# A change to a kernel

A Trainium2 kernel in raw Bass. Each change is traced through the code before it is run; then its result is given, and at the end why.

## The inputs

From the reference program:

~~~python
kernel_name = 'mk_prb_d1_jaxref_r8_9b9305'
~~~

The reference program's inputs, by name, type and shape:

~~~text
L0_attn_X: float32 [2, 1024, 256]
L0_attn_W_in: float32 [768, 256]
L0_attn_b_in: float32 [768]
L0_attn_W_out: float32 [256, 256]
L0_attn_b_out: float32 [256]
L0_ffn_gate_w: float32 [64, 256]
L0_ffn_gate_up_proj: float32 [64, 256, 192]
L0_ffn_down_proj: float32 [64, 96, 256]
L0_ffn_shared_gate_w: float32 [192, 256]
L0_ffn_shared_up_w: float32 [192, 256]
L0_ffn_shared_down_w: float32 [256, 192]
~~~

## The kernel

This version passes the check below. Parts that the changes do not touch are left out, as marked.

~~~python
from contextlib import ExitStack
import concourse.bass as bass
from concourse import mybir
F32 = mybir.dt.float32
F32R = mybir.dt.float32r
U32 = mybir.dt.uint32
I32 = mybir.dt.int32
ALU = mybir.AluOpType
ACT = mybir.ActivationFunctionType
AX_X = mybir.AxisListType.X
P = 128
D = 256
KD = D // P
T = 2048
NT = T // P
NG = 4
TG = NT // NG
GT = TG * P
SEQ_TILES = NT // 2
ROT = D // 2
E = 64
TOPK = 6
CAP = 64
I = 96
SI = 2 * I
NP = E // 2
NW = 3
ROW = D + E
# ... lines 29 to 31 left out
GATE0 = SH0 + 2 * SI
WCOLS = GATE0 + E
EPS = 1e-5
# ... lines 35 to 45 stand in the diff
B_H = 1
B_EO = 2
B_HT = 3
B_QK = (4, 5)
B_V = 6
B_A = 7
B_SH = (4, 5, 6)
B_SHD = 7
# ... lines 54 to 69 stand in the diff
          cos_t, sin_t, out, rows, sums):
# ... lines 71 to 83 stand in the diff
        def sb(name, shape, dt=F32):
            return ctx.enter_context(nc.sbuf_tensor(name, shape, dt))
        def sem(name):
            return ctx.enter_context(nc.semaphore(name))
        x = sb("x", [P, NT, D])
        scores = sb("scores", [P, NT, E])
# ... lines 90 to 102 left out
        ident = sb("ident", [P, P])
        ones = sb("ones", [P, P], F32R)
        bias_hl = sb("bias_hl", [P, QKV + D], F32R)
        cos = sb("cos", [P, SEQ_TILES, ROT])
        sin = sb("sin", [P, SEQ_TILES, ROT])
        stats = sb("stats", [P, NT, 6])
        mv = sb("mv", [P, NT, 2])
        var = sb("var", [P, NT])
        rstd = sb("rstd", [P, NT])
        minus_half = sb("minus_half", [P, TG])
        kconst_i = sb("kconst_i", [P, NT], I32)
        kconst = sb("kconst", [P, NT])
# ... lines 115 to 124 left out
        cand = sb("cand", [P, CAP])
        other = sb("other", [E, CAP])
        slots = sb("slots", [E, 2, CAP])
# ... lines 128 to 136 left out
        rot_q = sb("rot_q", [P, 2, ROT])
        rot_k = sb("rot_k", [P, 2, ROT])
# ... lines 139 to 154 left out
        hid = sb("hid", [P, I])
# ... lines 156 to 162 left out
        key = woA[:, :, :, :].rearrange("p s k d -> p (s k d)").rearrange("p (j h e) -> p j h e", h=2, e=E)
        keyT = eo[:, :, :].rearrange("p r d -> p (r d)")
        ps = ctx.enter_context(nc.psum_tensor("ps", [P, 8, 512], F32))
        x_in = [sem(f"x_in{g}") for g in range(NG)]
# ... lines 167 to 175 left out
        vconst_ok = sem("vconst_ok")
# ... lines 177 to 181 left out
        resid_ok = sem("resid_ok")
        chunk_ok = sem("chunk_ok")
        hi_ok = sem("hi_ok")
        lo_ok = sem("lo_ok")
# ... lines 186 to 191 left out
        scores_ok = sem("scores_ok")
        xn_out = [sem(f"xn_out{g}") for g in range(NG)]
        scores_out = sem("scores_out")
# ... lines 195 to 197 left out
        qkv_copied = sem("qkv_copied")
        v_copied = sem("v_copied")
        qrot_ok = sem("qrot_ok")
        kv_ok = sem("kv_ok")
# ... lines 202 to 212 left out
        shd_ok = sem("shd_ok")
        shadd_ok = sem("shadd_ok")
# ... lines 215 to 219 left out
        gu_in = [sem(f"gu_in{r}") for r in range(NW)]
        dn_in = [sem(f"dn_in{r}") for r in range(NW)]
# ... lines 222 to 233 left out
        sum_in = [sem(f"sum_in{g}") for g in range(NT // PART)]
# ... lines 235 to 238 left out
        def tiles(g):
            return range(TG * g, TG * g + TG)
        def logits(t):
            j = t % TG
            return ps[:, B_LOGITS[t // TG % 2], E * j:E * j + E]
        def w_cols(n):
            return slice(2 * P * n, min(2 * P * n + 2 * P, GATE0))
        def rotate(eng, done, a, tmp, c, s):
            pairs = a[:, 0:ROT].rearrange("p (h two) -> p h two", two=2)
            done(eng.tensor_tensor(tmp[:, 0, :], a[:, 0:ROT], c, ALU.mult))
# ... lines 249 to 262 stand in the diff
            for g in range(NG):
                sp.dma_start(x[:, TG * g:TG * g + TG, :], x_d[:, TG * g:TG * g + TG, :]).then_inc(x_in[g], 16)
            sp.dma_start(w_raw[:, 0:6, :], W_in.rearrange("(n p) d -> p n d", p=P)).then_inc(win_in, 16)
            for b, n in ((b_in, 0), (b_out, QKV)):
                for r in (0, 32):
                    sp.dma_start(bias[r:r + 1, n:n + b.shape[0]], b.rearrange("(a n) -> a n", a=1)).then_inc(bias_in, 16)
            def weights(i):
                if i >= NW:
                    sp.wait_ge(up_ok, i - NW + 1)
                sp.dma_start(gu[:, i % NW, :, :, :],
                             gate_up[2 * i:2 * i + 2].rearrange("e (p k) n -> p e k n", k=KD)).then_inc(gu_in[i % NW], 16)
                if i >= NW:
                    sp.wait_ge(down_ok, i - NW + 1)
                sp.dma_start(dn[:, i % NW, :, :], down[2 * i:2 * i + 2].rearrange("e i d -> i e d")).then_inc(dn_in[i % NW], 16)
            sums_p = sums.rearrange("(p n) d -> p n d", p=P)
            share = 2 * SUMROWS // P // 3
            for g in range(NG):
                sp.wait_ge(xn_ok, TG * g + TG)
                sp.dma_start(rows_d[:, TG * g:TG * g + TG, 0:D], xn[:, TG * g:TG * g + TG, :]).then_inc(xn_out[g], 16)
                if g == 0:
                    sp.dma_start(cos[:, :, :], cos_t.rearrange("(n p) d -> p n d", p=P)).then_inc(table_in, 16)
                    sp.dma_start(sin[:, :, :], sin_t.rearrange("(n p) d -> p n d", p=P)).then_inc(table_in, 16)
                elif g == 1:
                    sp.dma_start(w_raw[:, 8, :], sh_gate[0:P, :]).then_inc(sh_in, 16)
                    sp.dma_start(w_raw[0:SI - P, 9, :], sh_gate[P:SI, :]).then_inc(sh_in, 16)
                    sp.dma_start(w_raw[SI - P:P, 9, :], sh_up[P:SI, :]).then_inc(sh_in, 16)
                    sp.dma_start(w_raw[:, 10, :], sh_up[0:P, :]).then_inc(sh_in, 16)
# ... lines 290 to 303 stand in the diff
            sums_d = sums.rearrange("(s r) d -> s r d", s=2)
            for n in range(NT // PART):
                part = slice(PART * P * n, PART * P * n + PART * P)
                sp.dma_start(q[:, PART * n:PART * n + PART, :],
                             sums_d[0, part, :].rearrange("(n p) d -> p n d", p=P)).then_inc(sum_in[n], 16)
                if n >= 4:
                    sp.wait_ge(total_ok, n - 3)
                sp.dma_start(w_raw[:, PART * (n % 4):PART * (n % 4) + PART, :],
                             sums_d[1, part, :].rearrange("(n p) d -> p n d", p=P)).then_inc(sum_in[n], 16)
            sp.wait_ge(out_done, 16 * NT // PART)
        @block.gpsimd
        def _(pool):
            steps = [0]
            def done(ins):
                steps[0] += 1
                ins.then_inc(gstep, 1)
                pool.wait_ge(gstep, steps[0])
            done(pool.memset(ident[:, :], 0.0))
            pool.affine_select(out=ident[:, :], in_=ident[:, :], compare_op=ALU.not_equal, fill=1.0, base=0,
                               pattern=[[-1, P]], channel_multiplier=1).then_inc(ident_ok, 1)
            pool.wait_ge(ident_ok, 1)
            done(pool.memset(minus_half[:, :], -0.5))
            done(pool.memset(base[0:P // 2, :], float(T)))
            done(pool.memset(base[P // 2:P, :], float(T + SUMROWS)))
            done(pool.iota(kconst_i[:, :], pattern=[[-P, NT]], base=T, channel_multiplier=-1))
            done(pool.iota(cpart_i[0:P // 2, :], pattern=[[0, 1]], base=0, channel_multiplier=1))
            pool.iota(cpart_i[P // 2:P, :], pattern=[[0, 1]], base=0, channel_multiplier=1).then_inc(iota_ok, 1)
            pool.wait_ge(iota_ok, 1)
            def rstds(g):
                pool.wait_ge(var_ok, g + 1)
                s = slice(TG * g, TG * g + TG)
                pool.tensor_tensor(rstd[:, s], var[:, s], minus_half[:, :], ALU.pow).then_inc(rstd_ok, 1)
            def residual(g):
                pool.wait_ge(xn_ok, TG * g + TG)
                s = slice(TG * g, TG * g + TG)
                pool.tensor_tensor(x[:, s, :], x[:, s, :], xn[:, s, :], ALU.add).then_inc(resid_ok, 1)
            def group_scores(g):
                pool.wait_ge(exp_ok, TG * g + TG)
                pool.wait_ge(einv_ok, g + 1)
                s = slice(TG * g, TG * g + TG)
                pool.tensor_tensor(scores[:, s, :], expo[:, g % 2, :, :],
                                   einv[:, s].unsqueeze(2).to_broadcast([P, TG, E]), ALU.mult).then_inc(scores_ok, 1)
            def weight_low(n, c):
                pool.wait_ge(hi_ok, number[c] + 1)
# ... lines 348 to 353 left out
                else:
                    st = stage.rearrange("p (k m) -> p k m", k=2)
                    done(pool.tensor_tensor(sdT_lo[:, 0, :], st[:, 0, :], sdT_hi[:, 0, :].bitcast(F32), ALU.subtract))
                    pool.tensor_tensor(sdT_lo[0:SI - P, 1, :], st[0:SI - P, 1, :],
                                       sdT_hi[0:SI - P, 1, :].bitcast(F32), ALU.subtract).then_inc(wlo_ok, 1)
            def inverse_norm(t):
                pool.wait_ge(qkv_copied, t + 1)
                done(pool.tensor_scalar(ssm[:, t:t + 1], ss[:, t:t + 1], 1e-24, None, ALU.max))
                pool.tensor_tensor(rnorm[:, t:t + 1], ssm[:, t:t + 1], minus_half[:, 0:1], ALU.pow).then_inc(rnorm_ok, 1)
            n_low = 0
            for g in range(NG):
                rstds(g)
# ... lines 366 to 372 stand in the diff
                    n_low += 1
                elif c[0] == "qkv":
# ... lines 375 to 382 stand in the diff
                    pool.wait_ge(wsl_ok, 2 * (i - 3))
                pool.indirect_dma_start(gx[:, i % 4, :], None, rows[:, :],
                                        bass.IndirectOffsetOnAxis(ap=from_row[:, i:i + 1], axis=0),
                                        bounds_check=T - 1, oob_is_err=False).then_inc(gx_in[i % 4], 16)
            pool.wait_ge(index_ok, 1)
            for g in range(NG):
                pool.wait_ge(xn_out[g], 16)
# ... lines 390 to 408 stand in the diff
            def qkv_copy(t):
                act.wait_ge(qkv_ok, t + 1)
                bank = ps[:, B_QK[t % 2], :]
                act.wait_ge(xn_out[t // TG], 16)
                act.wait_ge(resid_ok, t // TG + 1)
                act.activation(q[:, t, :], bank[:, 0:D], ACT.Copy)
                if t >= 3:
                    act.wait_ge(kv_ok, t - 2)
                act.activation(k[:, t % 3, :], bank[:, D:2 * D], ACT.Copy)
                act.activation(v[:, t % 3, :], ps[:, B_V, 0:D], ACT.Copy).then_inc(v_copied, 1)
                if t:
                    act.wait_ge(qkv_copied, t)
                act.activation(ksq[:, :], bank[:, D:2 * D], ACT.Square,
                               accum_out=ss[:, t:t + 1]).then_inc(qkv_copied, 1)
            n_low = 0
# ... lines 424 to 430 stand in the diff
                                   ACT.Copy).then_inc(hi_ok, 1)
                elif c[0] == "x":
                    g, kd = c[1] // 2, c[1] % 2
                    act.activation(xT_hi[:, kd, GT * g:GT * g + GT], bank, ACT.Copy).then_inc(hi_ok, 1)
                elif c[0] == "w":
# ... lines 436 to 439 left out
                    act.activation(w_stage[:, n_low % 2, 0:KD * m], bank[:, 0:KD * m], ACT.Copy)
                    act.activation(wT_hi[:, :, cols], bank[:, 0:KD * m].rearrange("p (k m) -> p k m", k=KD),
                                   ACT.Copy).then_inc(hi_ok, 1)
                    n_low += 1
                elif c[0] == "sd":
                    act.wait_ge(wlo_ok, n_low - 1)
                    b2 = bank.rearrange("p (k m) -> p k m", k=2)
# ... lines 447 to 450 left out
                    act.activation(sdT_hi[0:SI - P, 1, :], b2[0:SI - P, 1, :], ACT.Copy).then_inc(hi_ok, 1)
                    n_low += 1
                elif c[0] == "wo":
# ... lines 454 to 460 stand in the diff
                    for j in range(TG):
                        t = TG * g + j
# ... lines 463 to 469 stand in the diff
                if i >= 2:
                    act.wait_ge(up_ok, i - 1)
                act.activation(gxT[:, i % 2, :, :], ps[:, B_GXT, 0:D].rearrange("p (k c) -> p k c", k=KD),
                               ACT.Copy).then_inc(gxT_ok, 1)
            def silu(i):
# ... lines 475 to 477 left out
                act.activation(sg[:, :], ps[:, B_H, 0:I], ACT.Silu).then_inc(sg_ok, 1)
# ... lines 479 to 481 left out
            for i in range(NP):
                if i + 2 < NP:
# ... lines 484 to 487 left out
                act.activation(hidT[:, :], ps[0:I, B_HT, 0:P], ACT.Copy).then_inc(hidT_ok, 1)
                if i + 1 < NP:
                    silu(i + 1)
# ... lines 491 to 497 stand in the diff
                            act.wait_ge(shid_ok, 2 * g)
                        act.activation(sh_sg[:, 0, :], ps[:, B_SH[0], :], ACT.Silu).then_inc(silu_ok, 1)
                        act.activation(sh_sg[0:SI - P, 1, :], ps[0:SI - P, B_SH[1], :], ACT.Silu).then_inc(silu_ok, 1)
                        act.wait_ge(shid_ok, 2 * g + 1)
                        if g:
                            act.wait_ge(shd_ok, 2 * g)
# ... lines 504 to 506 left out
                    elif f[0] == "qt":
# ... lines 508 to 511 left out
                        act.activation(qT_hi[:, t % 2, :, :], ps[:, B_QT[t % 2], 0:D].rearrange("p (k c) -> p k c", k=KD),
                                       ACT.Copy).then_inc(qhi_ok, 1)
            for n in range(NT // PART):
                act.wait_ge(total_ok, n + 1)
                act.dma_start(out_d[:, PART * n:PART * n + PART, :], x[:, PART * n:PART * n + PART, :]).then_inc(out_done, 16)
            act.wait_ge(out_done, 16 * NT // PART)
# ... lines 518 to 520 left out
        def _(pe):
            def a_sum(t):
                pe.wait_ge(kv_ok, t + 1)
                pe.wait_ge(rnorm_ok, t + 1)
                for h in range(KD):
                    mm = pe.matmul(ps[:, B_A, 2 * (t // SEQ_TILES) + h:2 * (t // SEQ_TILES) + h + 1],
                                   kv[:, t % 3, P * h:P * h + P], rnorm[:, t:t + 1],
                                   start=(t == 0 and h == 0), stop=(t == NT - 1), skip_group_check=True)
                mm.then_inc(a_ok, 1)
            def project(t):
                if t == 0:
                    pe.wait_ge(wlo_ok, 3)
                    pe.wait_ge(hi_ok, number[("w", 2)] + 1)
                    pe.wait_ge(bias_ok, 1)
                if t >= 2:
                    pe.wait_ge(qkv_copied, t - 1)
                for o, cols in ((ps[:, B_QK[t % 2], :], slice(0, 2 * D)), (ps[:, B_V, 0:D], slice(2 * D, 3 * D))):
                    if t and cols.start:
                        pe.wait_ge(v_copied, t)
                    mms = [(ones[:, :], bias_hl[:, cols])]
                    mms += [(a[:, kd, P * t:P * t + P], b[:, kd, cols])
                            for kd in range(KD) for a, b in passes(xT_hi, xT_lo, wT_hi, wT_lo)]
                    for m, (a, b) in enumerate(mms):
                        mm = pe.matmul(o, a, b, start=(m == 0), stop=(m == len(mms) - 1))
                mm.then_inc(qkv_ok, 1)
# ... lines 546 to 559 stand in the diff
                    tr.then_inc(chunk_ok, 1)
                elif c[0] == "x":
                    g, kd = c[1] // 2, c[1] % 2
                    for j, t in enumerate(tiles(g)):
                        pe.wait_ge(xn_ok, t + 1)
                        tr = pe.transpose(bank[:, P * j:P * j + P], xn[:, t, P * kd:P * kd + P], ident[:, :])
                    tr.then_inc(chunk_ok, 1)
                elif c[0] == "w":
                    pe.wait_ge(*((win_in, 16) if c[1] < 3 else (sh_in, 64)))
                    blocks = (w_cols(c[1]).stop - w_cols(c[1]).start) // P
                    for b in range(blocks):
                        for kd in range(KD):
                            src = 2 * c[1] + b if c[1] < 3 else 2 * c[1] + b + 2
                            at = P * (blocks * kd + b)
                            tr = pe.transpose(bank[:, at:at + P], w_raw[:, src, P * kd:P * kd + P], ident[:, :])
                    tr.then_inc(chunk_ok, 1)
                elif c[0] == "sd":
                    pe.wait_ge(sd_in, 16)
                    for b in range(2):
                        pe.transpose(bank[:, P * b:P * b + P], sd_raw[:, b, 0:P], ident[:, :])
                        tr = pe.transpose(bank[0:SI - P, D + P * b:D + P * b + P], sd_raw[:, b, P:SI], ident[:, :])
                    tr.then_inc(chunk_ok, 1)
                elif c[0] == "wo":
                    pe.wait_ge(wout_in, 16)
                    for kd in range(KD):
                        for b in range(2):
                            at = P * (2 * kd + b)
                            tr = pe.transpose(bank[:, at:at + P], w_raw[:, 6 + b, P * kd:P * kd + P], ident[:, :])
                    tr.then_inc(chunk_ok, 1)
                elif c[0] == "key":
                    pe.wait_ge(marked_ok, NG)
                    for j in range(4):
                        tr = pe.transpose(bank[:, P * j:P * j + P],
                                          key[:, 4 * c[1] + j, :, :].rearrange("p h e -> p (h e)"), ident[:, :])
                    tr.then_inc(chunk_ok, 1)
                elif c[0] == "logits":
                    g = c[1]
                    n = number[("x", 2 * g + 1)]
                    pe.wait_ge(hi_ok, n + 1)
                    pe.wait_ge(lo_ok, lows(n + 1))
                    if g >= 2:
                        pe.wait_ge(shifted_ok, TG * (g - 1))
                    for t in tiles(g):
                        o = logits(t)
                        mms = [(a[:, kd, P * t:P * t + P], b[:, kd, GATE0:WCOLS])
                               for kd in range(KD) for a, b in passes(xT_hi, xT_lo, wT_hi, wT_lo)]
# ... lines 606 to 612 stand in the diff
                         ident[0:E, 0:E]).then_inc(slotsT_ok, 1)
            def gx_transposes(i):
                pe.wait_ge(gx_in[i % 4], 16 * (i // 4 + 1))
                if i:
                    pe.wait_ge(gxT_ok, i)
                for kd in range(KD):
                    tr = pe.transpose(ps[:, B_GXT, 0:D][:, P * kd:P * kd + P], gx[:, i % 4, kd:D:KD], ident[:, :])
                tr.then_inc(gtr_ok, 1)
            def shared_up(g, b):
                if g and b == 0:
                    pe.wait_ge(shid_ok, 2 * g)
                cols = slice(SH0 + P * b, SH0 + P * b + P)
                mms = [(w[:, kd, cols], xx[:, kd, GT * g:GT * g + GT])
                       for kd in range(KD) for w, xx in passes(wT_hi, wT_lo, xT_hi, xT_lo)]
                for m, (a, r) in enumerate(mms):
                    mm = pe.matmul(ps[:, B_SH[b], :], a, r, start=(m == 0), stop=(m == len(mms) - 1))
                mm.then_inc(shup_ok, 1)
            def shared_down(t2):
                g = t2 // 2
                pe.wait_ge(shhi_ok, 2 * g + 2)
                pe.wait_ge(shlo_ok, 2 * g + 2)
                if t2:
                    pe.wait_ge(shadd_ok, t2)
                else:
                    pe.wait_ge(woa_ok, 2)
                for half in range(2):
                    j = 2 * (t2 % 2) + half
                    mms = [(a[0:n, kt, P * j:P * j + P], b[0:n, kt, :])
                           for kt, n in ((0, P), (1, SI - P)) for a, b in passes(sh_hi, sh_lo, sdT_hi, sdT_lo)]
                    for m, (a, b) in enumerate(mms):
                        mm = pe.matmul(ps[:, B_SHD, D * half:D * half + D], a, b, start=(m == 0), stop=(m == len(mms) - 1))
                mm.then_inc(shd_ok, 1)
            def q_transposes(t):
                pe.wait_ge(qrot_ok, t + 1)
                pe.wait_ge(shid_ok, 2 * NG)
                if t >= 2:
                    pe.wait_ge(qhi_ok, t - 1)
                    pe.wait_ge(qlo_ok, t - 1)
                for kd in range(KD):
                    tr = pe.transpose(ps[:, B_QT[t % 2], 0:D][:, P * kd:P * kd + P], q[:, t, P * kd:P * kd + P], ident[:, :])
                tr.then_inc(qt_ok, 1)
            def dense(t):
                pe.wait_ge(qlo_ok, t + 1)
                if t == 0:
                    pe.wait_ge(shadd_ok, NT // 2)
                if t >= 2:
                    pe.wait_ge(dadd_ok, t - 1)
                s = t // SEQ_TILES
                mms = [(ones[:, :], bias_hl[:, QKV:QKV + D])]
                mms += [(a[:, t % 2, kd, :], b[:, s, kd, :])
                        for kd in range(KD) for a, b in passes(qT_hi, qT_lo, woA_hi, woA_lo)]
                for m, (a, b) in enumerate(mms):
                    mm = pe.matmul(ps[:, B_OUT[t % 2], 0:D], a, b, start=(m == 0), stop=(m == len(mms) - 1))
                mm.then_inc(dense_ok, 1)
            pe.wait_ge(hi_ok, len(chunks))
            pe.wait_ge(index_ok, 1)
            def up(i):
                pe.wait_ge(gxT_ok, i + 1)
                pe.wait_ge(gu_in[i % NW], 16 * (i // NW + 1))
                if i:
                    pe.wait_ge(hid_ok, i)
                for kd in range(KD):
                    for e in range(2):
                        mm = pe.matmul(ps[CAP * e:CAP * e + CAP, B_H, 0:2 * I], gxT[:, i % 2, kd, CAP * e:CAP * e + CAP],
                                       gu[:, i % NW, e, kd, :], start=(kd == 0), stop=(kd == KD - 1))
                mm.then_inc(up_ok, 1)
            gx_transposes(0)
            up(0)
            gx_transposes(1)
            for i in range(NP):
                if i + 2 < NP:
# ... lines 684 to 687 left out
                pe.transpose(ps[0:I, B_HT, 0:P], hid[:, :], ident[:, :]).then_inc(ht_ok, 1)
                if i + 1 < NP:
                    up(i + 1)
                for f in FILL[i]:
                    if f[0] == "qkv":
                        project(f[1])
                    elif f[0] == "scale":
                        pe.wait_ge(qkv_copied, NT)
                        for t in range(NT - LAG, NT):
                            a_sum(t)
                    elif f[0] == "up":
                        shared_up(f[1], f[2])
                    elif f[0] == "down":
                        shared_down(f[1])
                    elif f[0] == "qt":
# ... lines 703 to 705 left out
                if i == NP - 1:
                    dense(NT - 1)
                pe.wait_ge(hidT_ok, i + 1)
                pe.wait_ge(dn_in[i % NW], 16 * (i // NW + 1))
                if i:
                    pe.wait_ge(eo_ok, i)
                for e in range(2):
                    mm = pe.matmul(ps[CAP * e:CAP * e + CAP, B_EO, 0:D], hidT[:, CAP * e:CAP * e + CAP],
                                   dn[:, i % NW, e, :], start=True, stop=True)
                mm.then_inc(down_ok, 1)
        @block.vector
        def _(dve):
            steps = [0]
            def step(ins):
                steps[0] += 1
                ins.then_inc(vstep, 1)
                return steps[0]
            def done(ins):
                dve.wait_ge(vstep, step(ins))
            def layer_stats(g):
                dve.wait_ge(x_in[g], 16)
                for t in tiles(g):
                    n = step(dve.bn_stats(stats[:, t, :], x[:, t, :]))
                dve.wait_ge(vstep, n)
                for t in tiles(g):
                    n = step(dve.bn_aggr(mv[:, t, :], stats[:, t, :]))
                dve.wait_ge(vstep, n)
                dve.tensor_scalar(var[:, TG * g:TG * g + TG], mv[:, TG * g:TG * g + TG, 1], EPS, None,
                                  ALU.add).then_inc(var_ok, 1)
            def normalise(g):
                dve.wait_ge(rstd_ok, g + 1)
                for t in tiles(g):
                    dve.tensor_scalar(xn[:, t, :], x[:, t, :], mv[:, t, 0:1], rstd[:, t:t + 1],
# ... lines 739 to 745 stand in the diff
                                      wT_hi[:, :, GATE0:WCOLS].bitcast(F32), ALU.subtract).then_inc(lo_ok, 1)
                else:
                    g, kd = c[1] // 2, c[1] % 2
                    s = slice(GT * g, GT * g + GT)
                    dve.tensor_tensor(xT_lo[:, kd, s], bank, xT_hi[:, kd, s].bitcast(F32), ALU.subtract).then_inc(lo_ok, 1)
            def choose(g):
                dve.wait_ge(logits_ok, g + 1)
                for t in tiles(g):
                    n = step(dve.max(best[:, t, :], logits(t)))
                dve.wait_ge(vstep, n)
                if g >= 2:
                    dve.wait_ge(exp_ok, TG * (g - 1))
                for j, t in enumerate(tiles(g)):
                    dve.tensor_scalar(shifted[:, g % 2, j, 0:E], logits(t), best[:, t, 0:1], LOWEST,
                                      ALU.subtract, ALU.max).then_inc(shifted_ok, 1)
                s = slice(TG * g, TG * g + TG)
                done(dve.tensor_tensor(best_sh[:, :, 0:TOPK], best[:, s, 0:TOPK],
                                       best[:, s, 0:1].to_broadcast([P, TG, TOPK]), ALU.subtract))
                done(dve.tensor_scalar(best_sh[:, :, 0:TOPK], best_sh[:, :, 0:TOPK], LOWEST, None, ALU.max))
                dve.wait_ge(shifted_ok, TG * g + TG)
                for j in range(TG):
                    n = step(dve.match_replace(marked[:, j, :], best_sh[:, j, :], shifted[:, g % 2, j, :], CHOSEN))
                dve.wait_ge(vstep, n)
                j0 = TG * g % SEQ_TILES
                dve.scalar_tensor_tensor(out=key[:, j0:j0 + TG, g // 2, :], in0=marked[:, :, 0:E], scalar=CHOSEN,
                                         in1=kconst[:, s].unsqueeze(2).to_broadcast([P, TG, E]),
                                         op0=ALU.is_equal, op1=ALU.mult).then_inc(marked_ok, 1)
                dve.wait_ge(marked_ok, g + 1)
                dve.wait_ge(exp_ok, TG * g + TG)
                dve.reciprocal(einv[:, s], esum[:, s]).then_inc(einv_ok, 1)
            dve.memset(zeros[:, :], 0.0).then_inc(vconst_ok, 1)
            n = step(dve.memset(shifted[:, :, :, E:E + 2], PADDED))
            n = step(dve.memset(best_sh[:, :, TOPK:8], PADDED))
            n = step(dve.memset(bias_hl[:, :].bitcast(F32), 0.0))
            n = step(dve.memset(ones[:, :].bitcast(F32), 1.0))
            dve.wait_ge(iota_ok, 1)
            n = step(dve.tensor_copy(kconst[:, :], kconst_i[:, :]))
            n = step(dve.tensor_copy(cpart[:, :], cpart_i[:, :]))
            dve.wait_ge(vstep, n)
# ... lines 785 to 806 stand in the diff
            done(dve.tensor_copy(bias_top[32:33, :].bitcast(F32R), bias[32:33, :]))
            dve.tensor_tensor(bias_hl[32:33, :], bias[32:33, :], bias_top[32:33, :],
                              ALU.subtract).then_inc(bias_ok, 1)
            choose(3)
            dve.wait_ge(hi_ok, number[("key", 1)] + 1)
            for r in range(CAP // 8):
# ... lines 813 to 823 stand in the diff
            slotsT = ps[:, B_SLOTS, 0:E].rearrange("c (i two) -> c i two", two=2)
            n = step(dve.tensor_copy(keyc[0:CAP, :], slotsT[0:CAP, :, 0]))
            done(dve.tensor_copy(keyc[CAP:P, :], slotsT[CAP:P, :, 1]))
            n = step(dve.tensor_scalar(tokf[:, :], keyc[:, :], -1.0, float(T), ALU.mult, ALU.add))
            done(dve.tensor_scalar(padc[:, :], keyc[:, :], 0.0, cpart[:, :], ALU.is_equal, ALU.mult))
            n = step(dve.tensor_scalar(from_row[:, :], tokf[:, :], float(T - 1), None, ALU.min))
            done(dve.scalar_tensor_tensor(out=to_row[:, :], in0=padc[:, :], scalar=base[:, :], in1=keyc[:, :],
                                          op0=ALU.add, op1=ALU.subtract))
            dve.sem_inc(index_ok, 1)
            def scale_wout():
                dve.wait_ge(a_ok, NT)
                dve.wait_ge(hi_ok, number[("wo", 0)] + 1)
                done(dve.tensor_copy(acol[:, :], ps[:, B_A, 0:4]))
                for s in range(2):
                    for kd in range(KD):
                        a = acol[:, 2 * s + kd:2 * s + kd + 1]
                        n = step(dve.tensor_scalar(woA[:, s, kd, :], woT[:, kd, :], a, None, ALU.mult))
                    dve.wait_ge(vstep, n)
                    done(dve.tensor_copy(woA_hi[:, s, :, :], woA[:, s, :, :]))
# ... lines 843 to 851 stand in the diff
                    dve.wait_ge(hid_ok, i - 3)
                for e in range(2):
                    s = slice(CAP * e, CAP * e + CAP)
                    dve.tensor_copy(wsl[s, i % 4:i % 4 + 1], gx[s, i % 4, D + 2 * i + e:D + 2 * i + e + 1]).then_inc(wsl_ok, 1)
            def hidden(i):
# ... lines 857 to 860 left out
                dve.scalar_tensor_tensor(out=hid[:, :], in0=sg[:, :], scalar=wsl[:, i % 4:i % 4 + 1],
                                         in1=ps[:, B_H, I:2 * I], op0=ALU.mult, op1=ALU.mult).then_inc(hid_ok, 1)
            def add_dense(t):
                dve.wait_ge(dense_ok, t + 1)
                dve.wait_ge(shadd_ok, NT // 2)
                dve.tensor_tensor(x[:, t, :], ps[:, B_OUT[t % 2], 0:D], x[:, t, :], ALU.add).then_inc(dadd_ok, 1)
# ... lines 867 to 869 left out
            for i in range(NP):
                if i + 2 < NP:
# ... lines 872 to 883 stand in the diff
                            dve.wait_ge(shhi_ok, 2 * g)
                            dve.wait_ge(shlo_ok, 2 * g)
                        dve.tensor_tensor(sh_hid[:, 0, :], sh_sg[:, 0, :], ps[:, B_SH[2], :], ALU.mult).then_inc(shid_ok, 1)
                        dve.wait_ge(silu_ok, 2 * g + 2)
                        dve.tensor_tensor(sh_hid[0:SI - P, 1, :], sh_sg[0:SI - P, 1, :], ps[SI - P:P, B_SH[1], :],
                                          ALU.mult).then_inc(shid_ok, 1)
                        dve.wait_ge(shhi_ok, 2 * g + 1)
                        if g:
                            dve.wait_ge(shd_ok, 2 * g)
                        dve.tensor_tensor(sh_lo[:, 0, :], sh_hid[:, 0, :], sh_hi[:, 0, :].bitcast(F32),
                                          ALU.subtract).then_inc(shlo_ok, 1)
# ... lines 895 to 917 stand in the diff
                    dve.wait_ge(scattered, 16 * (i - 3))
                dve.tensor_copy(eo[:, i % 4, :], ps[:, B_EO, 0:D]).then_inc(eo_ok, 1)
            dve.wait_ge(dadd_ok, NT)
            for n in range(NT // PART):
                s = slice(PART * n, PART * n + PART)
                dve.wait_ge(sum_in[n], 32)
                dve.tensor_tensor(x[:, s, :], x[:, s, :], q[:, s, :], ALU.add).then_inc(half_sum, 1)
                dve.wait_ge(half_sum, n + 1)
                dve.tensor_tensor(x[:, s, :], x[:, s, :], w_raw[:, PART * (n % 4):PART * (n % 4) + PART, :],
                                  ALU.add).then_inc(total_ok, 1)
# ... lines 928 to 931 left out
def rope_tables(seq, rot):
# ... lines 933 to 936 left out
    return _np.cos(angle).astype(_np.float32), (_np.sin(angle) * sign).astype(_np.float32)
def kernel(**inputs):
# ... lines 939 to 945 left out
    named += list(zip(("cos_table", "sin_table"), rope_tables(1024, 128)))
# ... lines 947 to 957 left out
~~~

## The check

Each version is built for the chip and then run in the instruction-level simulator with its race detector on. The run must end, and the outputs must be finite and agree with the reference within bounds. A version can fail by a data race, a semaphore race, a deadlock, NaN or inf, wrong values, a read of memory that it has not written, or a refusal by the build. The simulator fills memory that was never written with NaN and refuses most reads of bytes that still belong to an earlier tile.

## Change 1, to the kernel above

~~~diff
--- before.py
+++ after.py
@@ -35,11 +35,12 @@
 LOWEST = -87.3
 PADDED = 1.0
 CHOSEN = 2.0
-POOL_T = 8
 EARLY_T = 9
+WARM_UP = 12
 LAG = 3
 PART = 2
 B_CHUNK = (0, 1)
+B_CHUNK4 = (0, 1, 4, 5)
 B_LOGITS = (2, 3)
 B_SLOTS = 3
 B_GXT = 0
@@ -54,16 +55,21 @@
 B_QT = (4, 5)
 B_OUT = (6, 7)
 FILL = [[] for _ in range(NP)]
-for _t in range(EARLY_T, NT):
-    FILL[_t - EARLY_T] += [("qkv", _t)]
+for _t in range(NT):
+    FILL[_t] += [("rotq", _t)]
+    if _t >= EARLY_T:
+        FILL[_t - EARLY_T] += [("qkv", _t)]
 _at = NT - EARLY_T
-FILL[_at] += [("scale", 0)]
-for _g, _slots in enumerate(((0, 0, 1), (2, 2, 4), (6, 6, 8), (10, 10, 12))):
-    for _b, _i in enumerate(_slots):
-        FILL[_at + _i] += [("up", _g, _b)]
-for _t2, _i in reversed(list(enumerate((3, 4, 7, 8, 11, 12, 13, 13)))):
-    FILL[_at + _i] = [("down", _t2)] + FILL[_at + _i]
-_at += 14
+FILL[_at + 1] += [("scale", 0)]
+for _g in range(NG):
+    _s = _at + 4 * _g - (_g > 0)
+    for _b, _i in enumerate((0, 0, 1) if _g == 0 else (0, 1, 2)):
+        FILL[_s + _i] += [("up", _g, _b)]
+    _s = _at + 4 * _g + 2
+    FILL[_s] += [("hid", _g)]
+    FILL[_s + 1] += [("down", 2 * _g)]
+    FILL[_s + 2] += [("down", 2 * _g + 1)]
+_at += 4 * NG
 for _t in range(NT):
     FILL[_at + _t * (NP - _at) // NT] += [("qt", _t)]
 def build(nc, X, W_in, b_in, W_out, b_out, gate_w, gate_up, down, sh_gate, sh_up, sh_down,
@@ -71,13 +77,17 @@
     x_d = X.rearrange("b s d -> (b s) d").rearrange("(n p) d -> p n d", p=P)
     out_d = out.rearrange("b s d -> (b s) d").rearrange("(n p) d -> p n d", p=P)
     rows_d = rows.rearrange("(n p) c -> p n c", p=P)
-    order = [("gate", 0), ("x", 0), ("x", 1), ("x", 2), ("x", 3), ("w", 0)]
-    order += [("logits", 0), ("w", 1), ("x", 4), ("x", 5), ("logits", 1), ("w", 2), ("x", 6), ("x", 7)]
-    order += [("logits", 2), ("logits", 3), ("qkv", 0), ("key", 0), ("key", 1), ("qkv", 1), ("qkv", 2), ("qkv", 3)]
-    order += [("w", 3), ("w", 4), ("qkv", 4), ("qkv", 5), ("sd", 0), ("wo", 0)]
-    order += [("qkv", t) for t in range(6, EARLY_T)]
+    order = [("gate", 0), ("x", 0), ("x", 1), ("x", 2), ("x", 3), ("logits", 0), ("x", 4), ("x", 5), ("exp", 0)]
+    order += [("logits", 1), ("x", 6), ("x", 7), ("exp", 1), ("w", 0), ("logits", 2), ("w", 1), ("exp", 2)]
+    order += [("logits", 3), ("w", 2), ("w", 3), ("exp", 3), ("w", 4), ("key", 0), ("key", 1), ("qkv", 0)]
+    order += [("qkv", 1), ("sd", 0), ("wo", 0)]
+    order += [("qkv", t) for t in range(2, EARLY_T)]
     chunks = [c for c in order if c[0] in ("gate", "x", "w", "key", "sd", "wo")]
     number = {c: n for n, c in enumerate(chunks)}
+    before_qkv = [c for c in order[:order.index(("qkv", 0))] if c in number]
+    bank_of = {c: B_CHUNK4[n % 4] if c in before_qkv else B_CHUNK[n % 2] for n, c in enumerate(chunks)}
+    freed = {c: max([m + 1 for m, d in enumerate(chunks[:n]) if bank_of[d] == bank_of[c]], default=0)
+             for n, c in enumerate(chunks)}
     def lows(n):
         return sum(c[0] in ("gate", "x") for c in chunks[:n])
     with ExitStack() as ctx:
@@ -249,14 +259,14 @@
             done(eng.tensor_tensor(tmp[:, 1, :].rearrange("p (h two) -> p h two", two=2), pairs[:, :, ::-1],
                                    s.rearrange("p (h two) -> p h two", two=2), ALU.mult))
             return eng.tensor_tensor(a[:, 0:ROT], tmp[:, 0, :], tmp[:, 1, :], ALU.add)
-        def rotate_tile(eng, done, t):
-            c, s = cos[:, t % SEQ_TILES, :], sin[:, t % SEQ_TILES, :]
+        def tables(t):
+            return cos[:, t % SEQ_TILES, :], sin[:, t % SEQ_TILES, :]
+        def rotate_k(eng, done, t):
             eng.wait_ge(qkv_copied, t + 1)
-            done(rotate(eng, done, k[:, t % 3, :], rot_k, c, s))
+            done(rotate(eng, done, k[:, t % 3, :], rot_k, *tables(t)))
             if t >= 3:
                 eng.wait_ge(a_ok, t - 2)
             eng.tensor_tensor(kv[:, t % 3, :], k[:, t % 3, :], v[:, t % 3, :], ALU.mult).then_inc(kv_ok, 1)
-            rotate(eng, done, q[:, t, :], rot_q, c, s).then_inc(qrot_ok, 1)
         @block.sync
         def _(sp):
             sp.dma_start(w_raw[0:E, 11, :], gate_w).then_inc(gate_in, 16)
@@ -290,14 +300,17 @@
                 elif g == 2:
                     sp.dma_start(sd_raw[:, :, :], sh_down.rearrange("(n p) i -> p n i", p=P)).then_inc(sd_in, 16)
                     sp.dma_start(w_raw[:, 6:8, :], W_out.rearrange("(n p) d -> p n d", p=P)).then_inc(wout_in, 16)
+            for n in range(NG):
+                sp.wait_ge(scores_ok, n + 1)
+                sp.dma_start(rows_d[:, TG * n:TG * n + TG, D:ROW], scores[:, TG * n:TG * n + TG, :]).then_inc(scores_out, 16)
+            weights(0)
+            weights(1)
+            weights(2)
+            sp.wait_ge(vconst_ok, 1)
             for n in range(3):
                 sp.dma_start(sums_p[:, share * n:share * n + share, :],
                              zeros[:, None, :].to_broadcast([P, share, D])).then_inc(zero_out, 16)
-                sp.wait_ge(scores_ok, n + 1)
-                sp.dma_start(rows_d[:, TG * n:TG * n + TG, D:ROW], scores[:, TG * n:TG * n + TG, :]).then_inc(scores_out, 16)
-            sp.wait_ge(scores_ok, NG)
-            sp.dma_start(rows_d[:, NT - TG:NT, D:ROW], scores[:, NT - TG:NT, :]).then_inc(scores_out, 16)
-            for i in range(NP):
+            for i in range(NW, NP):
                 weights(i)
             sp.wait_ge(scattered, 16 * NP)
             sp.wait_ge(qt_ok, NT)
@@ -366,7 +379,7 @@
             for c in order:
                 if c[0] == "x" and c[1] % 2:
                     residual(c[1] // 2)
-                elif c[0] == "logits":
+                elif c[0] == "exp":
                     group_scores(c[1])
                 elif c[0] in ("w", "sd"):
                     weight_low(n_low, c)
@@ -375,8 +388,7 @@
                     if c[1] == 0:
                         pool.wait_ge(table_in, 32)
                     inverse_norm(c[1])
-                    if c[1] < POOL_T:
-                        rotate_tile(pool, done, c[1])
+                    rotate_k(pool, done, c[1])
             def gather(i):
                 if i >= 4:
                     pool.wait_ge(gtr_ok, i - 3)
@@ -390,19 +402,21 @@
             pool.wait_ge(scores_out, 16 * NG)
             for i in range(4):
                 gather(i)
+            gather(4)
+            gather(5)
             pool.wait_ge(zero_out, 48)
             for i in range(NP):
+                if i + 6 < NP:
+                    gather(i + 6)
+                for f in FILL[i - 1] if i else []:
+                    if f[0] == "qkv":
+                        inverse_norm(f[1])
                 pool.wait_ge(eo_ok, i + 1)
                 if i:
                     pool.wait_ge(scattered, 16 * i)
                 pool.indirect_dma_start(sums[:, :], bass.IndirectOffsetOnAxis(ap=to_row[:, i:i + 1], axis=0),
                                         eo[:, i % 4, :], None, bounds_check=2 * SUMROWS - 1, oob_is_err=True,
                                         compute_op=ALU.add).then_inc(scattered, 16)
-                if i + 4 < NP:
-                    gather(i + 4)
-                for f in FILL[i]:
-                    if f[0] == "qkv":
-                        inverse_norm(f[1])
             pool.wait_ge(scattered, 16 * NP)
         @block.scalar
         def _(act):
@@ -424,7 +438,7 @@
             for c in order:
                 if c[0] in ("gate", "x", "w", "key", "sd", "wo"):
                     n = number[c]
-                    bank = ps[:, B_CHUNK[n % 2], :]
+                    bank = ps[:, bank_of[c], :]
                     act.wait_ge(chunk_ok, n + 1)
                 if c[0] == "gate":
                     act.activation(wT_hi[:, :, GATE0:WCOLS], bank[:, 0:KD * E].rearrange("p (k e) -> p k e", k=KD),
@@ -454,7 +468,7 @@
                     act.activation(woT[:, :, :], bank.rearrange("p (k m) -> p k m", k=KD), ACT.Copy).then_inc(hi_ok, 1)
                 elif c[0] == "key":
                     act.activation(keyT[:, 4 * P * c[1]:4 * P * c[1] + 4 * P], bank, ACT.Copy).then_inc(hi_ok, 1)
-                elif c[0] == "logits":
+                elif c[0] == "exp":
                     g = c[1]
                     if g >= 2:
                         act.wait_ge(scores_ok, g - 1)
@@ -463,7 +477,7 @@
                         act.wait_ge(shifted_ok, t + 1)
                         act.activation(expo[:, g % 2, j, :], shifted[:, g % 2, j, 0:E], ACT.Exp,
                                        accum_out=esum[:, t:t + 1]).then_inc(exp_ok, 1)
-                else:
+                elif c[0] == "qkv":
                     qkv_copy(c[1])
             def gxT_copy(i):
                 act.wait_ge(gtr_ok, i + 1)
@@ -491,7 +505,7 @@
                 for f in FILL[i]:
                     if f[0] == "qkv":
                         qkv_copy(f[1])
-                    elif f[0] == "up" and f[2] == 2:
+                    elif f[0] == "hid":
                         g = f[1]
                         act.wait_ge(shup_ok, 3 * g + 3)
                         if g:
@@ -546,14 +560,16 @@
                 if t >= LAG:
                     a_sum(t - LAG)
             pe.wait_ge(ident_ok, 1)
+            for _ in range(WARM_UP):
+                pe.transpose(ps[:, B_A, 0:P], ident[:, :], ident[:, :])
             pe.wait_ge(gate_in, 16)
             for c in order:
                 if c[0] in ("gate", "x", "w", "key", "sd", "wo"):
                     n = number[c]
-                    bank = ps[:, B_CHUNK[n % 2], :]
-                    if n >= 2:
-                        pe.wait_ge(hi_ok, n - 1)
-                        pe.wait_ge(lo_ok, lows(n - 1))
+                    bank = ps[:, bank_of[c], :]
+                    if freed[c]:
+                        pe.wait_ge(hi_ok, freed[c])
+                        pe.wait_ge(lo_ok, lows(freed[c]))
                 if c[0] == "gate":
                     for kd in range(KD):
                         tr = pe.transpose(bank[:, E * kd:E * kd + E], w_raw[0:E, 11, P * kd:P * kd + P], ident[0:E, 0:E])
@@ -606,7 +622,7 @@
                         for m, (a, b) in enumerate(mms):
                             mm = pe.matmul(o, a, b, start=(m == 0), stop=(m == len(mms) - 1))
                     mm.then_inc(logits_ok, 1)
-                else:
+                elif c[0] == "qkv":
                     project(c[1])
             pe.wait_ge(slots_ok, 1)
             pe.transpose(ps[:, B_SLOTS, 0:E], slots[:, :, :].rearrange("e two c -> e (two c)"),
@@ -739,7 +755,7 @@
                                       ALU.subtract, ALU.mult).then_inc(xn_ok, 1)
             def low_part(c):
                 n = number[c]
-                bank = ps[:, B_CHUNK[n % 2], :]
+                bank = ps[:, bank_of[c], :]
                 dve.wait_ge(hi_ok, n + 1)
                 if c[0] == "gate":
                     dve.tensor_tensor(wT_lo[:, :, GATE0:WCOLS], bank[:, 0:KD * E].rearrange("p (k e) -> p k e", k=KD),
@@ -785,22 +801,22 @@
             layer_stats(0)
             layer_stats(1)
             normalise(0)
+            low_part(("gate", 0))
             normalise(1)
-            low_part(("gate", 0))
             layer_stats(2)
             low_part(("x", 0))
             low_part(("x", 1))
             layer_stats(3)
+            normalise(2)
             low_part(("x", 2))
             low_part(("x", 3))
-            normalise(2)
-            choose(0)
             normalise(3)
             low_part(("x", 4))
             low_part(("x", 5))
-            choose(1)
+            choose(0)
             low_part(("x", 6))
             low_part(("x", 7))
+            choose(1)
             choose(2)
             dve.wait_ge(bias_in, 64)
             n = step(dve.tensor_copy(bias_hl[0:1, :], bias[0:1, :]))
@@ -813,11 +829,9 @@
                 done(dve.max(cand[:, 8 * r:8 * r + 8], keyT[:, :]))
                 if r + 1 < CAP // 8:
                     done(dve.match_replace(keyT[:, :], cand[:, 8 * r:8 * r + 8], keyT[:, :], -1.0))
-            done(dve.tensor_copy(other[:, :], cand[E:2 * E, :]))
-            done(dve.scalar_tensor_tensor(out=other[:, :], in0=cand[0:E, ::-1], scalar=0.0, in1=other[:, :],
-                                          op0=ALU.is_equal, op1=ALU.mult))
+            done(dve.tensor_copy(other[:, :], cand[E:2 * E, ::-1]))
             for copy in range(2):
-                n = step(dve.tensor_tensor(slots[:, copy, :], cand[0:E, :], other[:, ::-1], ALU.add))
+                n = step(dve.tensor_tensor(slots[:, copy, :], cand[0:E, :], other[:, :], ALU.max))
             dve.wait_ge(vstep, n)
             dve.sem_inc(slots_ok, 1)
             dve.wait_ge(slotsT_ok, 1)
@@ -843,9 +857,7 @@
                     dve.tensor_tensor(woA_lo[:, s, :, :], woA[:, s, :, :], woA_hi[:, s, :, :].bitcast(F32),
                                       ALU.subtract).then_inc(woa_ok, 1)
             dve.wait_ge(table_in, 32)
-            dve.wait_ge(qrot_ok, POOL_T)
-            for t in range(POOL_T, EARLY_T):
-                rotate_tile(dve, done, t)
+            dve.wait_ge(kv_ok, EARLY_T)
             def take_scores(i):
                 dve.wait_ge(gx_in[i % 4], 16 * (i // 4 + 1))
                 if i >= 4:
@@ -872,12 +884,24 @@
                     take_scores(i + 2)
                 if i + 1 < NP:
                     hidden(i + 1)
-                for f in FILL[i]:
+                for f in FILL[i - 1] if i else []:
                     if f[0] == "qkv":
-                        rotate_tile(dve, done, f[1])
+                        rotate_k(dve, done, f[1])
                     elif f[0] == "scale":
                         scale_wout()
-                    elif f[0] == "up" and f[2] == 2:
+                    elif f[0] == "down":
+                        t2 = f[1]
+                        xx = x[:, 2 * t2:2 * t2 + 2, :]
+                        dve.wait_ge(shd_ok, t2 + 1)
+                        dve.wait_ge(resid_ok, NG)
+                        dve.tensor_tensor(xx, ps[:, B_SHD, :].rearrange("p (n d) -> p n d", n=2), xx,
+                                          ALU.add).then_inc(shadd_ok, 1)
+                for f in FILL[i]:
+                    if f[0] == "rotq":
+                        t = f[1]
+                        dve.wait_ge(qkv_copied, t + 1)
+                        rotate(dve, done, q[:, t, :], rot_q, *tables(t)).then_inc(qrot_ok, 1)
+                    elif f[0] == "hid":
                         g = f[1]
                         dve.wait_ge(silu_ok, 2 * g + 1)
                         if g:
@@ -895,23 +919,17 @@
                         dve.wait_ge(shhi_ok, 2 * g + 2)
                         dve.tensor_tensor(sh_lo[0:SI - P, 1, :], sh_hid[0:SI - P, 1, :],
                                           sh_hi[0:SI - P, 1, :].bitcast(F32), ALU.subtract).then_inc(shlo_ok, 1)
-                    elif f[0] == "down":
-                        t2 = f[1]
-                        xx = x[:, 2 * t2:2 * t2 + 2, :]
-                        dve.wait_ge(shd_ok, t2 + 1)
-                        dve.wait_ge(resid_ok, NG)
-                        dve.tensor_tensor(xx, ps[:, B_SHD, :].rearrange("p (n d) -> p n d", n=2), xx,
-                                          ALU.add).then_inc(shadd_ok, 1)
                     elif f[0] == "qt":
-                        if f[1]:
-                            add_dense(f[1] - 1)
                         t = f[1]
                         dve.wait_ge(qhi_ok, t + 1)
                         if t >= 2:
                             dve.wait_ge(dense_ok, t - 1)
                         dve.tensor_tensor(qT_lo[:, t % 2, :, :], ps[:, B_QT[t % 2], 0:D].rearrange("p (k c) -> p k c", k=KD),
                                           qT_hi[:, t % 2, :, :].bitcast(F32), ALU.subtract).then_inc(qlo_ok, 1)
+                        if t >= 2:
+                            add_dense(t - 2)
                 if i == NP - 1:
+                    add_dense(NT - 2)
                     add_dense(NT - 1)
                 dve.wait_ge(down_ok, i + 1)
                 if i >= 4:
~~~

### Trace

1. Hunks in order.
 - Constants: POOL_T goes; WARM_UP and `B_CHUNK4 = (0, 1, 4, 5)` arrive.
 - FILL: rotq entries are added, scale moves to `_at + 1`, and up/hid/down are respaced.
 - `order`, `bank_of` and `freed` are new, and "exp" is split from "logits".
 - The rotation is split into `rotate_k` and rotq.
 - SP queue: score stores, three weight loads, then the zero stores behind vconst_ok.
 - Pool: rotates every prologue k, gathers 6 ahead, and takes inverse norms one slot later.
 - ACT: `bank_of`, exp and hid branches.
 - PE: 12 warm-up transposes into B_A, and waits on `freed[c]`.
 - DVE: low_part/choose order, `other`/`slots` computation, qkv/scale/down delayed by one slot, and add_dense delayed by one.

2. FILL with real numbers: `_at` = 7. qkv 9..15 sit in slots 0..6 and scale in slot 8. Ups are at 7,7,8; 10,11,12; 14,15,16; 18,19,20. Hids are at 9,13,17,21. Downs are at 10,11; 14,15; 18,19; 22,23. qt runs from slot 23 to 23 + 15*9//16 = 31. All lie within NP = 32.

3. Does the gather lead deadlock? gather(4) needs gtr_ok 1 and wsl_ok 2; gather(5) needs 2 and 4. `gx_transposes(0)` and `gx_transposes(1)` precede the PE loop. The DVE setup lines that would call take_scores are left out, and the count needs only tiles 0 and 1. In trip i, gather(i+6) needs gtr_ok i+3, the transpose of tile i+2, which belongs to PE trip i and does not need scatter i. The last is gather(31) at i = 25. No cycle is visible.

4. Does k rotation keep its three slots? Pool does tiles 0..8, and DVE waits `kv_ok, EARLY_T` before using rot_k. Tile 9 is rotated in DVE trip 1 and needs a_ok 7, which a_sum(6) gives in PE trip 0. qkv_copy(12) in trip 3 needs kv_ok 10, given in DVE trip 1. Tile 15 is rotated in trip 7, before scale in trip 9. PE's scale in slot 8 waits for that kv, which DVE trip 7 supplies. It closes. rot_q is now used by DVE alone; rotq(15) is in trip 15, before the first qt in 23.

5. Slots computation: cand[0:E] is descending and `other` is the reversed second half. Each half has 64 entries, positive keys first and then zeros or less. If an expert's tokens from both sequences together fit in CAP, the maximum picks the positive one, as the sum did. The copy from partition 64 to 0 has a single input. The reversed read of cand is a plain negative step. No fault shows.

6. The chunk banks are next. Chunk numbers from the new order: gate 0, x0..x3 = 1..4, x4, x5 = 5, 6, x6, x7 = 7, 8, w0, w1, w2, w3, w4 = 9, 10, 11, 12, 13, key0 = 14, key1 = 15, sd = 16, wo = 17. All through key1 stand before ("qkv", 0), so they use `B_CHUNK4[n % 4]`. w1 = 10 has index 2, bank 4; w2 = 11 has index 3, bank 5; w3 is bank 0 and w4 bank 1; key0 = 14 is bank 4 and key1 = 15 is bank 5. sd falls in bank 0 with freed = 13 and wo in bank 1 with freed = 14, both correct.

7. Who else writes banks 4 and 5? `B_QK = (4, 5)`, and project(0) writes bank 4 and project(1) bank 5. Does project(0) wait for key0 to be copied out? Its waits are `wlo_ok, 3`, `hi_ok, number[("w", 2)] + 1` = 12, and `bias_ok, 1`. The copy of key0 out of bank 4, `act.activation(keyT[...], bank, ACT.Copy).then_inc(hi_ok, 1)`, raises hi_ok to 15. Twelve does not cover it.

8. Is it covered indirectly? PE before project(0): key0 waits marked_ok 4 and freed = 11; key1 waits freed = 12; four transposes each, then chunk_ok. bias_ok comes from DVE ahead of choose(3), so before marked_ok 4, and is already up. wlo_ok 3 is for weights 0..2. v_copied and qkv_copied waits apply only for t >= 1 or t >= 2. Nothing from ACT after chunk_ok 15 is awaited. ACT starts reading 512 columns of bank 4 on chunk_ok 15, while PE runs four more transposes and then opens project(0) in bank 4 with start=True. For key1 the gap before project(1) is all of project(0), equally without a wait: project(1) waits only v_copied 1 before the V part, after the bank 5 matmuls.

9. ACT's own order does not help: key0, key1, then qkv_copy(0) order the ACT reads, but PE writes bank 4 before anything waits for them. The Trainium skill's PSUM page states that a TensorE write and a ScalarE read in one bank and quadrant at once is a collision, and that the reader mostly gets wrong data. So the pair is unordered on every schedule.

10. The later use of bank 5: shared_up(0, 1) in slot 7 has no wait for g = 0. Formerly scale preceded it with `pe.wait_ge(qkv_copied, NT)`; now scale is in slot 8. qkv_copy(15) reads bank 5 in ACT trip 6 after silu(7). The printed PE waits of trip 7 ahead of it reach at most silu(7) on ACT, not qkv_copy(15). Lines 684 to 687 are left out; on the printed lines this is a second unordered pair, of the same kind.

11. Warm-up writes in bank 7 precede a_sum on the same engine and its start flag, and no other engine reads bank 7 before a_sum. The zero stores now wait vconst_ok, and the accumulating scatters still wait zero_out 48. add_dense(t-2) at qt t precedes dense(t)'s need of dadd_ok t-1; dense's call lines are left out.

12. Ranking: the unordered PE write of project(0) over bank 4, still being copied as key0, comes first, and the same on bank 5 for key1 follows. The slot 7 pair comes later. Wrong keys would be a consequence, but the race detector should report the conflict earlier. The forecast is a data race in PSUM.

Verdict before the run: it fails with a data race (chance of passing: 5 in 100).

### Result

The version failed with a data race.

~~~text
PsumBankConflict: PSUM bank conflict (core 0): Activation READ(ps) and the earlier PE WRITE(ps) both use PSUM bank 4, partitions 0-31, and nothing orders them: the earlier instruction is PE instruction #175 and engine Activation is only synchronized with PE instructions through #164.
Prior Instruction I-1618 :  PE Matmult out=[dt.float32@ps_set+2048:[[4096, 128], [1, 512]]] in=[dt.float32r@wT_hi_set+1216:[[2432, 128], [1, 512]], dt.float32r@xT_lo_set+2048:[[4096, 128], [1, 128]]] start_tensor_calc=False stop_tensor_calc=True tile_size=(128, 128) tile_position=(0, 0) 
Current Instruction I-832 : ACT Activation wait:S[chunk_ok]>=15 out=[dt.float32@eo_set:[[1024, 128], [1, 512]]] in=[dt.float32@ps_set+2048:[[4096, 128], [1, 512]], 0, 1, 0] func=ActivationFunctionType.Copy  update:S[hi_ok]++1
~~~

## Trying a fix

Steps 7 to 9 hold: PE #175, project(0), and ACT's key0 copy (chunk_ok>=15) share bank 4. project(0) and project(1) must await hi_ok 15 and 16; shared_up(0, 0) must await qkv_copied NT (step 10). Likely dense(0) in slot 23 deadlocks against slot-24 shadd_ok 8.

~~~diff
--- before.py
+++ after.py
@@ -70,5 +70,5 @@
     FILL[_s + 1] += [("down", 2 * _g)]
     FILL[_s + 2] += [("down", 2 * _g + 1)]
-_at += 4 * NG
+_at += 4 * NG + 1
 for _t in range(NT):
     FILL[_at + _t * (NP - _at) // NT] += [("qt", _t)]
@@ -549,4 +549,6 @@
                 if t >= 2:
                     pe.wait_ge(qkv_copied, t - 1)
+                else:
+                    pe.wait_ge(hi_ok, number[("key", t)] + 1)
                 for o, cols in ((ps[:, B_QK[t % 2], :], slice(0, 2 * D)), (ps[:, B_V, 0:D], slice(2 * D, 3 * D))):
                     if t and cols.start:
@@ -638,4 +640,6 @@
                 if g and b == 0:
                     pe.wait_ge(shid_ok, 2 * g)
+                if g == 0 and b == 0:
+                    pe.wait_ge(qkv_copied, NT)
                 cols = slice(SH0 + P * b, SH0 + P * b + P)
                 mms = [(w[:, kd, cols], xx[:, kd, GT * g:GT * g + GT])
~~~

ACT copies both key chunks before qkv_copy(0), and supplies qkv_copied 16 in trip 6, so the added waits close no cycle. qt now runs from slot 24 to 24 + 15*8//16 = 31; DVE trip 24 supplies shadd_ok 8 before awaiting down_ok 25. The left-out dense calls, and any alias of zeros whose stores moved later, remain the main risks; a pass is more likely than not. Chance of passing: 77 in 100.

The patched version failed with a data race.

~~~text
RaceCondition: Single-core race (core 0)
WRITE(rot_q) without proper synchronization with prior op READ(rot_q) which is DVE instruction #247, but this WRITE is only synchronized with DVE instructions through #246.
Prior Instruction I-3433 : DVE TensorTensor wait:S[vstep]>=141 out=[dt.float32@q_set+1792:[[4096, 128], [1, 128]]] in=[dt.float32@rot_q_set:[[256, 128], [1, 128]], dt.float32@rot_q_set+128:[[256, 128], [1, 128]]] op=AluOpType.add  update:S[qrot_ok]++1
Current Instruction I-3446 : DVE TensorTensor wait:S[qkv_copied]>=9 out=[dt.float32@rot_q_set:[[256, 128], [1, 128]]] in=[dt.float32@q_set+2048:[[4096, 128], [1, 128]], dt.float32@cos_set:[[1024, 128], [1, 128]]] op=AluOpType.mult  update:S[vstep]++1
~~~

### A second try, on top of the first

The first fault is gone, and one that it hid now shows. I-3433, DVE #247, is the final add of rotq(7): it writes q at 1792 = 7*256, reads rot_q and raises only qrot_ok. I-3446 is the first multiply of rotq(8), q at 2048, which writes rot_q after qkv_copied>=9; DVE is synchronized only through #246. Up to trip 7, rotate_k in the same trip waits on later vstep counts that cover the previous add. FILL[7] holds no qkv, so trip 8 has no such wait. The change set this off by giving rotq its own branch without an order between tiles. The repair must order each rotq behind the previous add; waiting for qrot_ok t does that for all sixteen tiles. rotate_k writes rot_k only behind done(...), so it needs nothing.

~~~diff
--- before.py
+++ after.py
@@ -905,4 +905,6 @@
                         t = f[1]
                         dve.wait_ge(qkv_copied, t + 1)
+                        if t:
+                            dve.wait_ge(qrot_ok, t)
                         rotate(dve, done, q[:, t, :], rot_q, *tables(t)).then_inc(qrot_ok, 1)
                     elif f[0] == "hid":
~~~

Before rotq(t) only t increments of qrot_ok exist, all from earlier DVE adds, so the wait is exact, covers the read of rot_q and cannot deadlock. The simulator has by now got past the key copies and into the loop. What remains untried is the later part: most of the shared expert slots, the moved qt slots and the left-out dense calls. Their counts were followed by hand and close, so a pass is likely. Chance of passing: 79 in 100.

The patched version passed the check.

The pass confirms that the waits suffice together. No run tested the bank 5 waits or the later qt start alone, and nothing ran on a chip. The first try's "shared_up(0, 0) must await qkv_copied NT" is too strong: step 10's pair is `shared_up(0, 1)`. Its deadlock was a guess at left-out dense calls. The patch gives up a slot of qt spread; moving the `shadd_ok` wait in `dense` from t == 0 to t == 1, its first write to bank 7, was another way, and scale's `pe.wait_ge(qkv_copied, NT)` is now redundant.

## Why change 1 failed

The deciding rule, from the PSUM page of the Trainium skill and the first message, is that accesses by two engines to one bank and quadrant must be ordered. Before the change, chunks used only banks 0 and 1, disjoint from `B_QK`. A chip could be harmed too: nothing prevents the overlap, and keys spoiled by a colliding read would send tokens astray.

The second fault falls under the check's rule that a DVE write must be ordered behind an earlier DVE read of the same bytes by an increment that has been waited for or by an explicit drain. Before the change, `rotate_tile` ran the k rotation's `done(...)` waits ahead of each q rotation, and they covered the previous q add. That a chip would spoil rot_q here is not shown.

The trace in hindsight. The forecast was right. Step 8 decided it, with step 7's count of hi_ok 12 against the needed 15; both hold.

The message settles bank 4 only. The key 1 pair on bank 5 was never run by itself; the patched version holds it with hi_ok 16. Step 10's pair, `shared_up(0, 1)` against `qkv_copy(15)` on bank 5, was not run by itself either. The patched version lacks it, since the g = 0, b = 0 call now waits `qkv_copied, NT`.

Step 11 left open where dense(0) is called. In slot 23 its shadd_ok 8 wait would need DVE's trip 24, a likely hang that the trace did not follow; no run showed it, and the patched version starts qt in slot 24.

Step 4 noted that rot_q is now used by DVE alone, but did not ask whether one q rotation is waited for before the next writes rot_q. The first try's run reported just that, and the patched version adds `dve.wait_ge(qrot_ok, t)`.

To carry over. When a change gives a producer more PSUM banks or moves the phase that holds a wait, list every other user of each bank. For the first write of each next user, count whether its waits reach the previous reader's completion increment, directly or through another engine. Ask the same of a scratch buffer that one engine reuses, in the trips where the neighbouring waits are absent.
